# A change to a kernel

A Trainium2 kernel in raw Bass for eight cores. Each change is traced through the code before it is run; then its result is given, and at the end why.

## The inputs

From the reference program:

~~~python
kernel_name = 'mk_recurrent_d1_jaxref_2048_e7dc9e'
def setup_inputs(seed: int = 0):
    np.random.seed(seed)
    _w = jnp.asarray
    def _L0_attn_setup():
        import jax, jax.numpy as jnp
        import numpy as np
        import math
        DIM = 2048
        NUM_HEADS = 32
        HEAD_DIM = DIM // NUM_HEADS
        SEQ_LEN = 2048
        BATCH = 2
        ROPE_BASE = 10000.0
        def apply_rope(inputs, positions):
            head_dim = inputs.shape[-1]
            fraction = 2.0 * jnp.arange(head_dim // 2, dtype=inputs.dtype) / head_dim
            timescale = ROPE_BASE ** fraction
            sinusoid = positions[:, None] / timescale[None, None, :]
            sinusoid = sinusoid[..., None]
            sin = jnp.sin(sinusoid)
            cos = jnp.cos(sinusoid)
            first, second = jnp.split(inputs, 2, axis=-1)
            return jnp.concatenate([first * cos - second * sin, second * cos + first * sin], axis=-1)
        key = jax.random.key(seed)
        ks = jax.random.split(key, 9)
        s = 0.02
        inp = {'x': jax.random.normal(ks[0], (BATCH, SEQ_LEN, DIM), dtype=jnp.float32), 'wq_w': jax.random.normal(ks[1], (DIM, DIM), dtype=jnp.float32) * s, 'wq_b': jnp.zeros((DIM,), dtype=jnp.float32), 'wk_w': jax.random.normal(ks[2], (DIM, DIM), dtype=jnp.float32) * s, 'wk_b': jnp.zeros((DIM,), dtype=jnp.float32), 'wv_w': jax.random.normal(ks[3], (DIM, DIM), dtype=jnp.float32) * s, 'wv_b': jnp.zeros((DIM,), dtype=jnp.float32), 'wo_w': jax.random.normal(ks[4], (DIM, DIM), dtype=jnp.float32) * s, 'wo_b': jnp.zeros((DIM,), dtype=jnp.float32)}
        return inp
    _L0_attn_in = _L0_attn_setup()
    def _L0_ffn_setup():
        import jax, jax.numpy as jnp
        import numpy as np
        EPS = 1e-08
        def _quantize(w):
            gamma = jnp.mean(jnp.abs(w))
            return jnp.clip(jnp.round(w / (gamma + EPS)), -1.0, 1.0)
        def _bitlinear(x, w):
            return jnp.matmul(x, _quantize(w).T)
        key = jax.random.key(seed)
        k1, k2, k3, k4 = jax.random.split(key, 4)
        d, h = (2048, 5632)
        x = jax.random.normal(k1, (4, 2048, d), dtype=jnp.float32)
        w1 = jax.random.normal(k2, (h, d), dtype=jnp.float32)
        w2 = jax.random.normal(k3, (h, d), dtype=jnp.float32)
        w3 = jax.random.normal(k4, (d, h), dtype=jnp.float32)
        return {'x': x, 'w1': w1, 'w2': w2, 'w3': w3}
    _L0_ffn_in = _L0_ffn_setup()
    _d = {
        "L0_attn_x": _L0_attn_in["x"],
        "L0_attn_wq_w": _L0_attn_in["wq_w"],
        "L0_attn_wq_b": _L0_attn_in["wq_b"],
        "L0_attn_wk_w": _L0_attn_in["wk_w"],
        "L0_attn_wk_b": _L0_attn_in["wk_b"],
        "L0_attn_wv_w": _L0_attn_in["wv_w"],
        "L0_attn_wv_b": _L0_attn_in["wv_b"],
        "L0_attn_wo_w": _L0_attn_in["wo_w"],
        "L0_attn_wo_b": _L0_attn_in["wo_b"],
        "L0_ffn_w1": _L0_ffn_in["w1"],
        "L0_ffn_w2": _L0_ffn_in["w2"],
        "L0_ffn_w3": _L0_ffn_in["w3"],
    }
    _x0 = _d["L0_attn_x"]
    _d["L0_attn_x"] = jax.random.normal(jax.random.fold_in(jax.random.key(seed), 1), (8, 2048, 2048), dtype=_x0.dtype)
    del _x0
    return _d
~~~

## The kernel

This version passes the check below. Parts that the changes do not touch are left out, as marked.

~~~python
import contextlib
import numpy as np
import ml_dtypes
import concourse.bass as bass
import concourse.mybir as mybir
from concourse.bass_utils import run_bass_kernel_spmd
F32 = mybir.dt.float32
BF16 = mybir.dt.bfloat16
AF = mybir.ActivationFunctionType
ALU = mybir.AluOpType
AX = mybir.AxisListType
ESZ = {F32: 4, BF16: 2}
class Cfg:
    def __init__(self, L=2048, NH=32, H=5632):
        self.L = L
        self.NH = NH
        self.HD = 64
        self.D = NH * self.HD
        self.H = H
        self.LT = L // 128
        self.DT = self.D // 128
        self.HT = H // 128
        self.OC = self.D // 512
        self.QB = L // 512
class Region:
# ... lines 26 to 29 left out
        self.cur = 0
    def take(self, name, sh, dt):
        nb = (sh[1] * ESZ[dt] + 63) & ~63
        assert self.cur + nb <= self.size, f"{name}: region overflow {self.cur + nb} > {self.size}"
        t = self.nc.alloc_sbuf_tensor_at(name, sh, dt, offset=self.base + self.cur)
        self.cur += nb
        return t
    def reset(self):
        self.cur = 0
def build_nc(cfg: Cfg):
    L, D, H, NH = cfg.L, cfg.D, cfg.H, cfg.NH
    LT, DT, HT, OC, QB = cfg.LT, cfg.DT, cfg.HT, cfg.OC, cfg.QB
    nc = bass.Bass("TRN2", target_bir_lowering=False, detect_race_conditions=False)
    es = contextlib.ExitStack()
    x_in = nc.dram_tensor("x", [L, D], F32, kind="ExternalInput")
    w_in = {m: nc.dram_tensor(m, [D, D], F32, kind="ExternalInput") for m in ("wq", "wk", "wv", "wo")}
# ... lines 46 to 52 stand in the diff
    id_c = nc.dram_tensor("id_c", [128, 128], BF16, kind="ExternalInput")
    out_t = nc.dram_tensor("out", [L, D], F32, kind="ExternalOutput")
    wbf = {m: nc.dram_tensor(f"{m}_bf", [D, D], BF16, kind="Internal") for m in ("wq", "wk", "wv", "wo")}
    xnT_sc = nc.dram_tensor("xnT_sc", [D, L], BF16, kind="Internal")
# ... lines 57 to 81 stand in the diff
    RC = Region(nc, C_OFF, C_SZ)
    id_sb = SB("id_sb", [128, 128], BF16)
    ones_r = SB("ones_r", [1, 128], BF16)
    ones_rf = SB("ones_rf", [1, 128], F32)
# ... lines 86 to 93 stand in the diff
    th_t = SB("th_t", [1, 4], F32)
    thv = SB("thv", [128, 3], F32)
    nthv = SB("nthv", [128, 3], F32)
# ... lines 97 to 116 left out
    RB.cur = max(RB.cur, p1_end)
# ... lines 118 to 121 left out
    sqf = RB.take("sqf", [128, 512], BF16)
    rtmp2 = RB.take("rtmp2", [128, 512], BF16)
    wXT = [RC.take("wXT0", [128, DT * 512], BF16), RC.take("wXT1", [128, DT * 512], BF16)]
# ... lines 125 to 173 stand in the diff
        pstr = [PA("pstr0", [128, 1024], BF16), PA("pstr1", [128, 1024], BF16)]
# ... lines 175 to 187 left out
        ps5 = [PC("ps50", [128, 512]), PC("ps51", [128, 512])]
# ... lines 189 to 200 stand in the diff
    d_wxt = [SEM("d_wxt0"), SEM("d_wxt1")]
    d_bias = [SEM("d_bias0"), SEM("d_bias1")]
# ... lines 203 to 227 stand in the diff
    a_sd = SEM("a_ln_sqrt")
    p_tr = SEM("p_transposed")
    v_gr = SEM("v_gamma_reduced")
    v_th = SEM("v_threshold")
# ... lines 232 to 234 left out
    v_ro = SEM("v_rope")
# ... lines 236 to 245 stand in the diff
    p_sc = SEM("p_scores")
    a_ex = SEM("a_exp")
    v_mk = SEM("v_masked")
    p_cm = SEM("p_context")
    v_nv = SEM("v_normalised")
    p_bc = SEM("p_broadcast")
# ... lines 252 to 261 stand in the diff
    MAT = ("q", "k", "v")
# ... lines 263 to 272 stand in the diff
    for (n, qb, kt0) in TASKS:
        MK.append(MK[-1] + (2 if kt0 >= 4 * qb else 0))
# ... lines 275 to 277 left out
    for gi in range(2):
# ... lines 279 to 307 stand in the diff
        e.dma_start(out=sin_sb[:, :], in_=sin_c.ap()).then_inc(d_sin, 16)
        for gi in range(3 * OC):
            m, oc, wb = "w" + MAT[gi // OC], gi % OC, gi % 2
# ... lines 311 to 313 left out
            for dt in range(DT):
                e.dma_start(out=wXT[wb][:, dt * 512:(dt + 1) * 512],
                            in_=wbf[m].ap()[oc * 512:(oc + 1) * 512, dt * 128:(dt + 1) * 128],
                            transpose=True).then_inc(d_wxt[wb], 16)
# ... lines 318 to 327 left out
        for b in range(2):
            e.wait_ge(d_qkst[b], 16 * OC * LT)
# ... lines 330 to 336 left out
        for gi in range(NT + 2):
            if gi < NT and gi % 40 == 0 and gi // 40 + 1 < NH // 2:
                pm = gi // 40
# ... lines 340 to 363 stand in the diff
                e.wait_ge(p_o, LT * (oc - 1))
            for dt in range(DT):
                e.dma_start(out=woT[oc % 2][:, dt * 512:(dt + 1) * 512],
# ... lines 367 to 413 stand in the diff
                src, cw = gamma_src(j)
# ... lines 415 to 427 stand in the diff
                u = gi * LT + lt
# ... lines 429 to 446 left out
                    e.activation(sqf[:, :], qr[u % 2][:, :], AF.Square).then_inc(a_n2, 1)
# ... lines 448 to 456 stand in the diff
        e.wait_ge(v_nm, 9)
        for gi in range(NT + 2):
            if gi < NT:
                n, qb, kt0 = TASKS[gi]
                e.wait_ge(p_sc, gi + 1)
                if gi >= 3:
# ... lines 463 to 498 stand in the diff
                u = gi * LT + lt
                if gi == 0:
# ... lines 501 to 503 left out
                    for half in range(2):
                        if lt >= 1:
                            e.wait_ge(v_ln, LNS * (lt - 1) + 10 + half)
                        for j in range(8):
                            dt = half * 8 + j
                            ins = e.transpose(pstr[half][:, j * 128:(j + 1) * 128],
# ... lines 510 to 546 left out
        for gi in range(NT + 2):
            if gi < NT:
# ... lines 549 to 555 left out
                for j in range(2):
                    kt = kt0 + j
                    ins = e.matmul(psS[gi % 3][:, j * 512:(j + 1) * 512],
# ... lines 559 to 561 left out
            if gi >= 2:
# ... lines 563 to 572 left out
                for j in range(2):
                    kt = kt0 + j
                    vsl = bass.AP(VBUF, kt * (NH * 65) + n * 65, [[LT * NH * 65, 128], [1, 65]])
                    ins = e.matmul(psc[:, :], vsl, expb[g % 3][:, j * 512:(j + 1) * 512],
# ... lines 577 to 582 left out
        e.wait_ge(a_ex, NT)
        for oc in range(OC):
            for lt in range(LT):
# ... lines 586 to 589 left out
                if u >= 2:
                    e.wait_ge(v_o, u - 1)
                for dt in range(DT):
                    e.matmul(ps5[u % 2][:, :], CTX[:, dt * L + lt * 128:dt * L + lt * 128 + 128],
# ... lines 594 to 636 stand in the diff
                cw = gamma_src(j)[1]
# ... lines 638 to 655 stand in the diff
        e.memset(ones64[64:65, :], 1.0).then_inc(v_ms, 1)
# ... lines 657 to 659 left out
        for gi in range(3 * OC):
            oc = gi % OC
            for lt in range(LT):
# ... lines 663 to 728 left out
                else:
# ... lines 730 to 733 left out
                    vdst = bass.AP(VBUF, lt * (NH * 65) + oc * 8 * 65, [[LT * NH * 65, 128], [65, 8], [1, 64]])
                    e.wait_ge(p_mm, u + 1)
                    e.tensor_copy(vdst, pqkv[u % 3][:, :]).then_inc(v_vv, 1)
# ... lines 737 to 745 stand in the diff
                    if m >= 1:
                        e.wait_ge(v_th, 4 * m)
                    e.tensor_reduce(gacc[:, NGJ + m:NGJ + m + 1], gacc[:, GB[m]:GB[m + 1]],
                                    AX.X, ALU.add).then_inc(v_th, 1)
                    e.wait_ge(p_th, 2 * m + 1)
                    e.tensor_scalar(th_t[0:1, m:m + 1], pg[:, :], 0.5 / ne, 0.5e-8,
                                    ALU.mult, ALU.add).then_inc(v_th, 1)
                    e.wait_ge(p_th, 2 * m + 2)
                    e.tensor_copy(thv[:, m:m + 1], pb2[:, :]).then_inc(v_th, 1)
                    e.wait_ge(v_th, 4 * m + 3)
                    e.tensor_scalar_mul(nthv[:, m:m + 1], thv[:, m:m + 1], -1.0).then_inc(v_th, 1)
        for lt in range(LT):
# ... lines 758 to 776 left out
        for gi in range(NT + 2):
# ... lines 778 to 785 left out
            if gi >= 2:
                g = gi - 2
                n, qb, kt0 = TASKS[g]
                if kt0 + 2 == 4 * qb + 4:
                    q = n * QB + qb
                    e.wait_ge(p_cm, g + 1)
                    if q >= 1:
                        e.wait_ge(p_bc, q)
                    e.reciprocal(rcs[64:65, :], psc[64:65, :]).then_inc(v_nv, 1)
                    e.wait_ge(p_bc, q + 1)
                    if q >= 1:
                        e.wait_ge(v_nv, 3 * q)
                    e.tensor_copy(bcs[:, :], psbc[:, :]).then_inc(v_nv, 1)
                    e.wait_ge(v_nv, 3 * q + 2)
# ... lines 800 to 818 stand in the diff
                e.wait_ge(p_cm, NT)
# ... lines 820 to 871 stand in the diff
            oc = gi % OC
            if gi >= 2:
                e.wait_ge(p_mm, LT * (gi - 1))
            e.dma_start(out=bias_sl[gi % 2][0:1, :],
                        in_=b_in["b" + MAT[gi // OC]].ap()[0:1, oc * 512:(oc + 1) * 512]).then_inc(d_bias[gi % 2], 16)
            for lt in range(LT):
                u = gi * LT + lt
                if gi == 0:
                    e.wait_ge(v_ln, LNS * (lt + 1))
                    e.dma_start(out=bass.AP(xnT_sc, lt * 128, [[L, 128], [128 * L, DT], [1, 128]]),
                                in_=bass.AP(XNT, lt * 128, [[DT * L, 128], [L, DT], [1, 128]])).then_inc(d_xnt, 16)
                if gi < 2 * OC:
# ... lines 884 to 897 left out
                    e.tensor_tensor(tC, qeB, co, ALU.mult).then_inc(g_ro, 1)
                    e.tensor_tensor(tD, qeA, si, ALU.mult).then_inc(g_ro, 1)
# ... lines 900 to 903 left out
                    e.tensor_tensor(qrB, tC, tD, ALU.add).then_inc(g_ro, 1)
                    e.wait_ge(v_ro, 5 * u + 3)
                    e.wait_ge(g_ro, 3 * u + 3)
# ... lines 907 to 966 stand in the diff
        def _(e):
            sp_program(e)
        @block.scalar
        def _(e):
            act_program(e)
        @block.tensor
        def _(e):
            pe_program(e)
        @block.vector
        def _(e):
            dve_program(e)
        @block.gpsimd
        def _(e):
            pool_program(e)
    return nc
def make_consts(cfg: Cfg):
    L, NH, LT = cfg.L, cfg.NH, cfg.LT
# ... lines 984 to 991 left out
    sin_c = np.ascontiguousarray(
        sin.reshape(LT, 128, NH).transpose(1, 0, 2).reshape(128, LT * NH)
    ).astype(ml_dtypes.bfloat16)
# ... lines 995 to 1000 stand in the diff
    common = {
        "wq": np.ascontiguousarray(wq_, np.float32),
        "wk": np.ascontiguousarray(wk_, np.float32),
        "wv": np.ascontiguousarray(wv_, np.float32),
        "wo": np.ascontiguousarray(wo_, np.float32),
        "bq": np.ascontiguousarray(bq_, np.float32).reshape(1, -1),
# ... lines 1007 to 1015 stand in the diff
# ... lines 1016 to 1021 left out
def kernel(L0_attn_x, L0_attn_wq_w, L0_attn_wq_b, L0_attn_wk_w, L0_attn_wk_b,
           L0_attn_wv_w, L0_attn_wv_b, L0_attn_wo_w, L0_attn_wo_b,
           L0_ffn_w1, L0_ffn_w2, L0_ffn_w3):
    cfg = Cfg()
# ... lines 1026 to 1032 left out
~~~

## The check

Each version is built for the chip and then run in the instruction-level simulator with its race detector on. The run must end, and the outputs must be finite and agree with the reference within bounds. A version can fail by a data race, a semaphore race, a deadlock, NaN or inf, wrong values, a read of memory that it has not written, or a refusal by the build. The simulator fills memory that was never written with NaN and refuses most reads of bytes that still belong to an earlier tile. The race detector takes semaphore waits and drains, with what follows from them, as order. Queue order serves between TensorE's matmuls and transposes, except in the row-tile case below; on another engine it does not order a compute instruction's write after an earlier compute instruction's read, whatever the distance. It also counts as data races, when nothing orders them, two engines on one PSUM bank and 32-partition quadrant, reads included; two matmuls from different row tiles of one tiling mode into one bank and quadrant; and two Pool instructions in which different Q7 cores both read or both write the same 16 partitions, the cores being counted from each operand's start partition. A wait on an engine's compute instruction covers its earlier compute instructions. Most reads of SBUF or PSUM bytes last written under another tensor's name are refused, padding included.

## Change 1, to the kernel above

~~~diff
--- before.py
+++ after.py
@@ -46,7 +46,7 @@
     b_in = {m: nc.dram_tensor(m, [1, D], F32, kind="ExternalInput") for m in ("bq", "bk", "bv", "bo")}
     w1 = nc.dram_tensor("w1", [H, D], F32, kind="ExternalInput")
     w2 = nc.dram_tensor("w2", [H, D], F32, kind="ExternalInput")
-    w3 = nc.dram_tensor("w3", [D, H], F32, kind="ExternalInput")
+    w3 = nc.dram_tensor("w3", [H, D], F32, kind="ExternalInput")
     cos_c = nc.dram_tensor("cos_c", [128, LT * NH], BF16, kind="ExternalInput")
     sin_c = nc.dram_tensor("sin_c", [128, LT * NH], BF16, kind="ExternalInput")
     ut_c = nc.dram_tensor("ut_c", [128, 896], BF16, kind="ExternalInput")
@@ -57,25 +57,17 @@
     q_sc = nc.dram_tensor("q_sc", [L, D], BF16, kind="Internal")
     k_sc = nc.dram_tensor("k_sc", [L, D], BF16, kind="Internal")
     s_sc = nc.dram_tensor("s_sc", [L, D], BF16, kind="Internal")
-    w1q = nc.dram_tensor("w1q", [H, D], BF16, kind="Internal")
-    w2q = nc.dram_tensor("w2q", [H, D], BF16, kind="Internal")
-    w3q = nc.dram_tensor("w3q", [D, H], BF16, kind="Internal")
-    w1qT = nc.dram_tensor("w1qT", [H // 256, D * 256], BF16, kind="Internal")
-    w2qT = nc.dram_tensor("w2qT", [H // 256, D * 256], BF16, kind="Internal")
-    w3qT = nc.dram_tensor("w3qT", [D // 512, H * 512], BF16, kind="Internal")
+    hid_sc = nc.dram_tensor("hid_sc", [LT * 128, HT * 128], BF16, kind="Internal")
     def SB(n, sh, dt):
         return es.enter_context(nc.sbuf_tensor(n, sh, dt))
     def SEM(n):
         return es.enter_context(nc.semaphore(n))
-    TOP = nc.sbuf_top
+    C_SZ = 2 * DT * 1024 + 2 * (LT * NH * 2) + 2048
     A_SZ = DT * L * 2
-    B_SZ = max(HT * 1024 * 2, ((LT * NH * 65 * 2 + 63) & ~63) + 22528, 16 * D + 8 * H)
-    P4RC = H * 2 + 1024 + 1024 + 1792 + 6 * L * 2
-    C_SZ = max(max(2 * DT * 1024 + 2 * (LT * NH * 2) + 2048, P4RC) + 8192 + 4096 + 512,
-               3 * DT * 512 + 2048, 2 * HT * 512 + 8192)
-    A_OFF = TOP - A_SZ
-    B_OFF = A_OFF - B_SZ
-    C_OFF = B_OFF - C_SZ
+    B_SZ = A_SZ + 3 * 8192 + 4 * 4096
+    C_OFF = (nc.sbuf_top - C_SZ - A_SZ - B_SZ) // 64 * 64
+    A_OFF = C_OFF + C_SZ
+    B_OFF = A_OFF + A_SZ
     nc.sbuf_top = C_OFF
     RA = Region(nc, A_OFF, A_SZ)
     RB = Region(nc, B_OFF, B_SZ)
@@ -86,8 +78,7 @@
     ones_cf = SB("ones_cf", [128, 1], F32)
     GW = 1024
     NG1 = HT * (D // GW)
-    W3G = (H + GW - 1) // GW
-    NG3 = DT * W3G
+    NG3 = HT * (D // GW)
     NGJ = 2 * NG1 + NG3
     GB = [0, NG1, 2 * NG1, NGJ]
     gacc = SB("gacc", [128, NGJ + 4], F32)
@@ -125,49 +116,40 @@
     cos_sb = RC.take("cos_sb", [128, LT * NH], BF16)
     sin_sb = RC.take("sin_sb", [128, LT * NH], BF16)
     bias_sl = [RC.take("bias_sl0", [1, 512], BF16), RC.take("bias_sl1", [1, 512], BF16)]
-    RC.cur = max(RC.cur, P4RC)
-    dch = [RC.take("dch0", [128, 1024], F32), RC.take("dch1", [128, 1024], F32)]
-    q2a = RC.take("q2a", [128, 1024], BF16)
-    q2c = RC.take("q2c", [128, 1024], BF16)
     RA.reset()
     CTX = RA.take("CTX", [128, DT * L], BF16)
     RB.cur = vb_save
     expb = [RB.take(f"expb{i}", [128, 1024], BF16) for i in range(3)]
     RC.reset()
-    H2 = H // 2
-    rpb = [RC.take(f"rpb_{i}", [128, H2], BF16) for i in range(2)]
     rcs = RC.take("rcs", [128, 512], BF16)
     bcs = RC.take("bcs", [64, 512], BF16)
     ut_sb = RC.take("ut_sb", [128, 896], BF16)
     qtb = [RC.take(f"qtb{i}", [128, L], BF16) for i in range(3)]
     ktb = [RC.take(f"ktb{i}", [128, L], BF16) for i in range(3)]
-    W3W = H // 4
-    w3ch_rel = RB.cur
-    w3ch = RB.take("w3ch", [128, W3W], F32)
-    w3qa = RB.take("w3qa", [128, W3W], BF16)
-    w3qc = RB.take("w3qc", [128, W3W], BF16)
-    D2 = D // 2
-    rpb3 = [RB.take(f"rpb3_{i}", [128, D2], BF16) for i in range(2)]
-    RB.cur = 0
-    woT = [RB.take("woT0", [128, DT * 512], BF16), RB.take("woT1", [128, DT * 512], BF16)]
-    stile = [RB.take("st0", [128, 512], BF16), RB.take("st1", [128, 512], BF16)]
-    bias5 = [RB.take("bias5_0", [1, 512], BF16), RB.take("bias5_1", [1, 512], BF16)]
-    RA.reset()
-    RB.cur = 0
     RC.reset()
-    XNT2 = RA.take("XNT2", [128, DT * L], BF16)
-    HIDT = RB.take("HIDT", [128, HT * 1024], BF16)
-    w12b = [RC.take(f"w12b{i}", [128, DT * 256], BF16) for i in range(3)]
-    sgb = RC.take("sgb", [128, 256], BF16)
-    x2b = RC.take("x2b", [128, 256], BF16)
-    RC.cur = 0
-    w3b = [RC.take(f"w3b_{i}", [128, HT * 256], BF16) for i in range(2)]
-    RC.cur = max(RC.cur, 3 * ((DT * 512 + 63) & ~63) + 2 * 512)
-    gb6 = RC.take("gb6", [128, 256], BF16)
-    sob = [RC.take("sob0", [128, 256], BF16), RC.take("sob1", [128, 256], BF16)]
-    xob = [RC.take("xob0", [128, 256], F32), RC.take("xob1", [128, 256], F32)]
-    oub = [RC.take("oub0", [128, 256], F32), RC.take("oub1", [128, 256], F32)]
-    sgf6 = RC.take("sgf6", [128, 256], F32)
+    woT = [RC.take("woT0", [128, DT * 512], BF16), RC.take("woT1", [128, DT * 512], BF16)]
+    stile = [RC.take("st0", [128, 512], BF16), RC.take("st1", [128, 512], BF16)]
+    bias5 = [RC.take("bias5_0", [1, 512], BF16), RC.take("bias5_1", [1, 512], BF16)]
+    HH = HT // 2
+    w3a = [nc.alloc_sbuf_tensor_at(f"w3a{i}", [128, 1024], BF16,
+                                   offset=(A_OFF + i * 2048 if i < 32 else C_OFF + (i - 32) * 2048)) for i in range(HT)]
+    RC.cur = 12 * 2048
+    w3s = [RC.take(f"w3s{i}", [128, 512], F32) for i in range(2)]
+    hidb = [RC.take(f"hidb{i}", [128, 512], BF16) for i in range(4)]
+    sgb = [RC.take(f"sgb{i}", [128, 512], F32) for i in range(2)]
+    RB.reset()
+    XNT2 = RB.take("XNT2", [128, DT * L], BF16)
+    stg = [RB.take(f"stg{i}", [128, DT * 128], F32) for i in range(3)]
+    wb = [RB.take(f"wb{i}", [128, DT * 128], BF16) for i in range(4)]
+    RB.reset()
+    w3b = [RB.take(f"w3b{i}", [128, 1024], BF16) for i in range(32)]
+    hch = [RB.take(f"hch{i}", [128, HH * 128], BF16) for i in range(3)]
+    xob = RB.take("xob", [128, 1024], F32)
+    sob = RB.take("sob", [128, 1024], BF16)
+    RB.cur = A_SZ + 3 * 8192
+    w3b += [RB.take(f"w3b{i}", [128, 1024], BF16) for i in range(32, 40)]
+    RC.cur = 12 * 2048 + 2 * 2048
+    w3b += [RC.take(f"w3b{i}", [128, 1024], BF16) for i in range(40, HT)]
     with contextlib.ExitStack() as ps_a:
         def PA(n, sh, dt=F32):
             return ps_a.enter_context(nc.psum_tensor(n, sh, dt))
@@ -189,12 +171,12 @@
     with contextlib.ExitStack() as ps_d:
         def PD(n, sh):
             return ps_d.enter_context(nc.psum_tensor(n, sh, F32))
-        p61 = [PD(f"p61_{i}", [128, 512]) for i in range(2)]
-        p62 = [PD(f"p62_{i}", [128, 512]) for i in range(2)]
+        px1 = [PD(f"px1_{i}", [128, 512]) for i in range(4)]
+        px2 = [PD(f"px2_{i}", [128, 512]) for i in range(4)]
     with contextlib.ExitStack() as ps_e:
         def PE_(n, sh):
             return ps_e.enter_context(nc.psum_tensor(n, sh, F32))
-        p63 = [PE_(f"p63_{i}", [128, 2048]) for i in range(2)]
+        po = [PE_(f"po_{i}", [128, 1024]) for i in range(4)]
     d_id, d_cos, d_sin, d_ut = SEM("d_id"), SEM("d_cos"), SEM("d_sin"), SEM("d_ut")
     d_cast = {m: SEM("d_cast_" + m) for m in ("wq", "wk", "wv", "wo")}
     d_x = [SEM("d_x0"), SEM("d_x1")]
@@ -203,25 +185,19 @@
     d_gch = [SEM("d_gch0"), SEM("d_gch1")]
     d_xnt = SEM("d_xnt_st")
     d_qkst = [SEM("d_qkst0"), SEM("d_qkst1")]
-    d_dch = [SEM("d_dch0"), SEM("d_dch1")]
-    d_wqst = SEM("d_wqst")
-    d_rpb = [SEM("d_rpb0"), SEM("d_rpb1")]
-    d_rpst = [SEM("d_rpst0"), SEM("d_rpst1")]
-    d_w3ch = SEM("d_w3ch")
-    d_w3st = SEM("d_w3st")
-    d_rp3 = [SEM("d_rp30"), SEM("d_rp31")]
-    d_rp3st = [SEM("d_rp3st0"), SEM("d_rp3st1")]
     d_qt = [SEM(f"d_qt{i}") for i in range(3)]
     d_kt = [SEM(f"d_kt{i}") for i in range(3)]
     d_wo = [SEM("d_wo0"), SEM("d_wo1")]
     d_b5 = [SEM("d_b50"), SEM("d_b51")]
     d_sst = [SEM("d_sst0"), SEM("d_sst1")]
     d_xnt2 = SEM("d_xnt2")
-    d_w12 = [SEM(f"d_w12{i}") for i in range(3)]
-    d_w3b = [SEM("d_w3b0"), SEM("d_w3b1")]
-    d_xob = [SEM("d_xob0"), SEM("d_xob1")]
-    d_sob = [SEM("d_sob0"), SEM("d_sob1")]
-    d_out = [SEM("d_out0"), SEM("d_out1")]
+    d_stg = [SEM(f"d_stg{i}") for i in range(3)]
+    d_w3s = [SEM("d_w3s0"), SEM("d_w3s1")]
+    d_hst = [SEM(f"d_hid_st{i}") for i in range(4)]
+    d_hch = [SEM(f"d_hch{i}") for i in range(3)]
+    d_xob = SEM("d_xob")
+    d_sob = SEM("d_sob")
+    d_out = SEM("d_out")
     v_ms = SEM("v_memsets")
     v_ln = SEM("v_ln")
     a_sq = SEM("a_ln_square")
@@ -236,10 +212,6 @@
     g_ro = SEM("g_rope")
     a_n2 = SEM("a_qk_square")
     v_vv = SEM("v_v_evicted")
-    a_qa = SEM("a_w12_sign")
-    v_qt = SEM("v_w12_ternary")
-    a_w3 = SEM("a_w3_sign")
-    v_w3 = SEM("v_w3_ternary")
     v_nm = SEM("v_bound")
     p_nm = SEM("p_bound")
     a_nm = SEM("a_bound")
@@ -252,10 +224,12 @@
     p_o = SEM("p_oproj")
     v_o = SEM("v_oproj")
     p_f1, p_f2 = SEM("p_x1"), SEM("p_x2")
+    v_q = SEM("v_w12_ternary")
+    v_q3 = SEM("v_w3_ternary")
     a_sg = SEM("a_sigmoid")
-    v_x2 = SEM("v_x2")
     v_hd = SEM("v_hidden")
     p_w = SEM("p_down")
+    p_hc = SEM("p_hidden_read")
     a_g = SEM("a_silu")
     v_sg = SEM("v_gated")
     v_ou = SEM("v_out")
@@ -263,10 +237,6 @@
     invD = 1.0 / D
     LNS = 11
     NMS = 6 + LT
-    NQJ = 2 * HT * 2
-    NRP = 2 * DT * 2
-    NW3Q = DT * 4
-    NW3R = HT * 2
     TASKS = [(n, qb, kt0) for n in range(NH) for qb in range(QB) for kt0 in range(0, 4 * qb + 4, 2)]
     NT = len(TASKS)
     MK = [0]
@@ -279,29 +249,20 @@
         G_AFTER[gi] = min(30, NGJ - gj)
         gj += G_AFTER[gi]
     G_AFTER[2] = NGJ - gj
-    NEARLY = 10 * (3 * OC - 3)
-    BG = ([("quant", j) for j in range(NEARLY, NQJ)] + [("repack", r) for r in range(NRP)]
-          + [("w3q", k) for k in range(NW3Q)] + [("w3r", r) for r in range(NW3R)])
-    def background(tick):
-        if tick % 15:
-            return []
-        return BG[(tick // 15 - 1) * 8:(tick // 15) * 8]
-    assert (NT + 2) // 15 * 8 >= len(BG)
+    NW = 2 * HT
+    NU = HT * 4
+    NP = HT * 4
+    NN = 2 * LT
+    NK = 2 * NN
     def gamma_src(j):
-        if j < 2 * NG1:
-            wsrc = w1 if j < NG1 else w2
-            jj = j % NG1
-            return wsrc.ap()[(jj // 2) * 128:(jj // 2) * 128 + 128, (jj % 2) * GW:(jj % 2) * GW + GW], GW
-        jj = j - 2 * NG1
-        c0 = (jj % W3G) * GW
-        cw = min(GW, H - c0)
-        return w3.ap()[(jj // W3G) * 128:(jj // W3G) * 128 + 128, c0:c0 + cw], cw
-    def quant_slice(j, a, b):
-        t = a if j < NQJ // 2 else b
-        jj = j % (NQJ // 2)
-        return t.ap()[(jj // 2) * 128:(jj // 2) * 128 + 128, (jj % 2) * 1024:(jj % 2) * 1024 + 1024]
-    def w3_slice(k, t):
-        return t.ap()[(k // 4) * 128:(k // 4) * 128 + 128, (k % 4) * W3W:(k % 4) * W3W + W3W]
+        wsrc = (w1, w2, w3)[j // NG1]
+        jj = j % NG1
+        return wsrc.ap()[(jj // 2) * 128:(jj // 2) * 128 + 128, (jj % 2) * GW:(jj % 2) * GW + GW], GW
+    def w3_piece(j):
+        half, ht, q = j // (2 * HT), (j // 2) % HT, j % 2
+        return ht, half * 1024 + q * 512, (w3a, w3b)[half][ht][:, q * 512:(q + 1) * 512]
+    def out_slice(n, t):
+        return t.ap()[(n % LT) * 128:(n % LT) * 128 + 128, (n // LT) * 1024:(n // LT) * 1024 + 1024]
     def sp_program(e):
         e.dma_start(out=id_sb[:, :], in_=id_c.ap()).then_inc(d_id, 16)
         e.dma_start(out=cos_sb[:, :], in_=cos_c.ap()).then_inc(d_cos, 16)
@@ -340,24 +301,8 @@
                 if pm >= 2:
                     e.wait_ge(p_sc, (pm - 1) * 40)
                 qk_loads(pm + 1)
-            for kind, r in background(gi + 1):
-                if kind == "repack":
-                    mi, dt, hf = r // (2 * DT), (r // 2) % DT, r % 2
-                    e.wait_ge(d_wqst, 16 * (NQJ // 2) * (mi + 1))
-                    if r >= 2:
-                        e.wait_ge(d_rpst[r % 2], 16 * (r // 2))
-                    e.dma_start(out=rpb[r % 2][:, 0:H2],
-                                in_=(w1q, w2q)[mi].ap()[hf * H2:(hf + 1) * H2, dt * 128:(dt + 1) * 128],
-                                transpose=True).then_inc(d_rpb[r % 2], 16)
-                elif kind == "w3r":
-                    ht, hf = r // 2, r % 2
-                    e.wait_ge(d_w3st, 16 * NW3Q)
-                    if r >= 2:
-                        e.wait_ge(d_rp3st[r % 2], 16 * (r // 2))
-                    e.dma_start(out=rpb3[r % 2][:, 0:D2],
-                                in_=w3q.ap()[hf * D2:(hf + 1) * D2, ht * 128:(ht + 1) * 128],
-                                transpose=True).then_inc(d_rp3[r % 2], 16)
-        e.wait_ge(p_cm, NT)
+        e.wait_ge(v_nv, 3 * NH * QB)
+        e.wait_ge(p_bc, NH * QB)
         e.wait_ge(d_cast["wo"], 16)
         for oc in range(OC):
             if oc >= 2:
@@ -367,47 +312,59 @@
                             in_=wbf["wo"].ap()[oc * 512:(oc + 1) * 512, dt * 128:(dt + 1) * 128],
                             transpose=True).then_inc(d_wo[oc % 2], 16)
         e.wait_ge(d_xnt, 16 * LT)
-        e.wait_ge(p_o, OC * LT)
         for dt in range(DT):
             e.dma_start(out=XNT2[:, dt * L:(dt + 1) * L],
                         in_=xnT_sc.ap()[dt * 128:(dt + 1) * 128, :]).then_inc(d_xnt2, 16)
-        e.wait_ge(v_nv, 3 * NH * QB)
-        e.wait_ge(v_mk, MK[NT])
-        for b in range(2):
-            e.wait_ge(d_rpst[b], 16 * (NRP // 2))
-            e.wait_ge(d_rp3st[b], 16 * (NW3R // 2))
-        for lb in range(2):
-            for hc in range(HT // 2):
-                for k in range(2):
-                    i = (lb * (HT // 2) + hc) * 2 + k
-                    if i >= 3:
-                        e.wait_ge((p_f1, p_f2)[(i - 3) % 2], 4 * ((i - 3) // 2 + 1))
-                    if lb == 1 and hc == 0:
-                        e.wait_ge(p_w, 8)
-                    e.dma_start(out=w12b[i % 3][:, :],
-                                in_=bass.AP((w1qT, w2qT)[k], hc * (D * 256),
-                                            [[256, 128], [128 * 256, DT], [1, 256]])).then_inc(d_w12[i % 3], 16)
-            for ob2 in range(4):
-                y = lb * 4 + ob2
-                for h in range(2):
-                    if ob2 == 0:
-                        e.wait_ge(p_f1, 88 * (lb + 1))
-                        e.wait_ge(p_f2, 88 * (lb + 1))
-                        e.wait_ge(v_hd, 176 * (lb + 1))
-                    elif y >= 1:
-                        e.wait_ge(p_w, 2 * y)
-                    e.dma_start(out=w3b[h][:, :],
-                                in_=bass.AP(w3qT, ob2 * (H * 512) + h * (HT // 2) * 128 * 512,
-                                            [[512, 128], [128 * 512, HT // 2], [1, 512]])).then_inc(d_w3b[h], 16)
-                for ltq in range(2):
-                    for i8 in range(8):
-                        n = ((lb * 4 + ob2) * 2 + ltq) * 8 + i8
-                        lo = lb * 1024 + (ltq * 4 + i8 // 2) * 128
-                        ob = ob2 * 2 + i8 % 2
-                        if n >= 2:
-                            e.wait_ge(v_ou, n - 1)
-                        e.dma_start(out=xob[n % 2][:, :],
-                                    in_=x_in.ap()[lo:lo + 128, ob * 256:(ob + 1) * 256]).then_inc(d_xob[n % 2], 16)
+        def w12_load(i):
+            if i >= 3:
+                e.wait_ge(v_q, 2 * (i - 2))
+            e.dma_start(out=stg[i % 3][:, :],
+                        in_=(w1, w2)[i % 2].ap()[(i // 2) * 128:(i // 2) * 128 + 128, :]).then_inc(d_stg[i % 3], 16)
+        def w3_load(j):
+            ht, c0, _ = w3_piece(j)
+            if j >= 2:
+                e.wait_ge(v_q3, 2 * (j - 1))
+            e.dma_start(out=w3s[j % 2][:, :],
+                        in_=w3.ap()[ht * 128:(ht + 1) * 128, c0:c0 + 512]).then_inc(d_w3s[j % 2], 16)
+        def hid_load(k):
+            lt, half = (k // 2) % LT, k % 2
+            e.wait_ge(d_hst[lt // 4], 16 * (HH if k == 0 else HT))
+            if k < 3:
+                e.wait_ge(v_q, 2 * NW)
+            else:
+                e.wait_ge(p_hc, k - 2)
+            e.dma_start(out=hch[k % 3][:, :],
+                        in_=hid_sc.ap()[lt * 128:(lt + 1) * 128,
+                                        half * HH * 128:(half + 1) * HH * 128]).then_inc(d_hch[k % 3], 16)
+        for i in range(3):
+            w12_load(i)
+        e.wait_ge(p_o, OC * LT)
+        e.wait_ge(d_sst[0], 16 * (OC * LT // 2))
+        e.wait_ge(d_sst[1], 16 * (OC * LT // 2))
+        w3_load(0)
+        w3_load(1)
+        for ht in range(HT):
+            for k in range(2):
+                if 2 * ht + 3 + k < NW:
+                    w12_load(2 * ht + 3 + k)
+                w3_load(2 * ht + 2 + k)
+        for k in range(3):
+            hid_load(k)
+        for n in range(NN):
+            if n < LT:
+                for j in range(2 * HT + 2 + n * 6, min(2 * HT + 2 + n * 6 + 6, NP)):
+                    w3_load(j)
+            if n >= 1:
+                e.wait_ge(d_out, 16 * n)
+            else:
+                e.wait_ge(v_q, 2 * NW)
+            e.dma_start(out=xob[:, :], in_=out_slice(n, x_in)).then_inc(d_xob, 16)
+            if n >= 1:
+                e.wait_ge(v_sg, n)
+            e.dma_start(out=sob[:, :], in_=out_slice(n, s_sc)).then_inc(d_sob, 16)
+            for k in (2 * n + 3, 2 * n + 4):
+                if k < NK:
+                    hid_load(k)
     def act_program(e):
         def gamma_loads(j0, k):
             for j in range(j0, j0 + k):
@@ -415,13 +372,6 @@
                 if j >= 2:
                     e.wait_ge(v_gr, j - 1)
                 e.dma_start(out=gch[j % 2][:, 0:cw], in_=src).then_inc(d_gch[j % 2], 16)
-        def quant(j):
-            e.wait_ge(d_dch[j % 2], 16 * (j // 2 + 1))
-            e.wait_ge(v_th, 4 * (j // (NQJ // 2)) + 4)
-            if j >= 1:
-                e.wait_ge(v_qt, 2 * j)
-            e.activation(q2a[:, :], dch[j % 2][:, :], AF.Sign,
-                         bias=nthv[:, j // (NQJ // 2):j // (NQJ // 2) + 1]).then_inc(a_qa, 1)
         gj = 0
         for gi in range(3 * OC):
             for lt in range(LT):
@@ -448,9 +398,6 @@
             if gi < 3:
                 gamma_loads(gj, G_AFTER[gi])
                 gj += G_AFTER[gi]
-            else:
-                for j in range(10 * (gi - 3), 10 * (gi - 2)):
-                    quant(j)
         for i in range(2):
             e.wait_ge(v_nm, 3 + i)
             e.activation(mx[:, 2 + i:3 + i], mx[:, i:i + 1], AF.Sqrt).then_inc(a_nm, 1)
@@ -463,36 +410,38 @@
                     e.wait_ge(p_cm, gi - 2)
                 e.activation(expb[gi % 3][:, :], psS[gi % 3][:, :], AF.Exp,
                              bias=negm[:, n:n + 1], scale=0.125).then_inc(a_ex, 1)
-            for kind, k in background(gi + 1):
-                if kind == "quant":
-                    quant(k)
-                elif kind == "w3q":
-                    e.wait_ge(d_w3ch, 16 * (k + 1))
-                    if k >= 1:
-                        e.wait_ge(v_w3, 2 * k)
-                    e.activation(w3qa[:, :], w3ch[:, :], AF.Sign, bias=nthv[:, 2:3]).then_inc(a_w3, 1)
         for oc in range(OC):
             for lt in range(LT):
                 u = oc * LT + lt
                 e.wait_ge(v_o, u + 1)
                 e.dma_start(out=s_sc.ap()[lt * 128:(lt + 1) * 128, oc * 512:(oc + 1) * 512],
                             in_=stile[u % 2][:, :]).then_inc(d_sst[u % 2], 16)
-        for lb in range(2):
-            for f in range(88 * lb, 88 * lb + 88):
-                for sub in range(2):
-                    e.wait_ge(p_f1, f + 1)
-                    if 2 * f + sub >= 1:
-                        e.wait_ge(v_hd, 2 * f + sub)
-                    e.activation(sgb[:, :], p61[f % 2][:, sub * 256:sub * 256 + 256], AF.Sigmoid,
-                                 scale=0.5).then_inc(a_sg, 1)
-            for t in range(8 * lb, 8 * lb + 8):
-                for i8 in range(8):
-                    n = t * 8 + i8
-                    e.wait_ge(p_w, t + 1)
-                    if n >= 1:
-                        e.wait_ge(v_sg, n)
-                    e.activation(gb6[:, :], p63[t % 2][:, i8 * 256:i8 * 256 + 256], AF.Silu,
-                                 scale=0.5).then_inc(a_g, 1)
+        def hid_store(u):
+            ht, lb = u // 4, u % 4
+            e.wait_ge(v_hd, u + 1)
+            e.dma_start(out=bass.AP(hid_sc, lb * 4 * 128 * HT * 128 + ht * 128,
+                                    [[HT * 128, 128], [128 * HT * 128, 4], [1, 128]]),
+                        in_=hidb[lb][:, :].rearrange("p (a c) -> p a c", a=4)).then_inc(d_hst[lb], 16)
+        for u in range(NU):
+            e.wait_ge(p_f1, u + 1)
+            if u >= 2:
+                e.wait_ge(v_hd, u - 1)
+            else:
+                e.wait_ge(d_sst[u % 2], 16 * (OC * LT // 2))
+            e.activation(sgb[u % 2][:, :], px1[u % 4][:, :], AF.Sigmoid).then_inc(a_sg, 1)
+            if u >= 1:
+                hid_store(u - 1)
+        hid_store(NU - 1)
+        def out_store(n):
+            e.wait_ge(v_ou, n + 1)
+            e.dma_start(out=out_slice(n, out_t), in_=xob[:, :]).then_inc(d_out, 16)
+        for n in range(NN):
+            e.wait_ge(p_w, n + 1)
+            e.activation(po[n % 4][:, :], po[n % 4][:, :], AF.Silu).then_inc(a_g, 1)
+            if n >= 1:
+                out_store(n - 1)
+        out_store(NN - 1)
+        e.wait_ge(d_out, 16 * NN)
     def pe_program(e):
         for gi in range(3 * OC):
             for lt in range(LT):
@@ -594,43 +543,41 @@
                              woT[oc % 2][:, dt * 512:(dt + 1) * 512], start=(dt == 0), stop=False)
                 e.matmul(ps5[u % 2][:, :], ones_r[:, :], bias5[oc % 2][0:1, :],
                          start=False, stop=True).then_inc(p_o, 1)
-        for lb in range(2):
-            for f in range(88 * lb, 88 * lb + 88):
-                hc, htl, ls = f // 4, (f // 2) % 2, f % 2
-                lo = lb * 1024 + ls * 512
-                if f == 0:
-                    e.wait_ge(d_xnt2, 16 * DT)
-                    e.wait_ge(v_o, OC * LT)
-                if f == 88:
-                    e.wait_ge(a_g, 64)
-                for k, (pp, sem) in enumerate(((p61, p_f1), (p62, p_f2))):
-                    i = hc * 2 + k
-                    if f % 4 == 0:
-                        e.wait_ge(d_w12[i % 3], 16 * (i // 3 + 1))
-                    if f % 88 >= 2:
-                        e.wait_ge(v_hd, 2 * (f - 1))
-                    for dt in range(DT):
-                        ins = e.matmul(pp[f % 2][:, :],
-                                       w12b[i % 3][:, dt * 256 + htl * 128:dt * 256 + htl * 128 + 128],
-                                       XNT2[:, dt * L + lo:dt * L + lo + 512],
-                                       start=(dt == 0), stop=(dt == DT - 1))
-                    ins.then_inc(sem, 1)
-            for t in range(8 * lb, 8 * lb + 8):
-                y, ltq = t // 2, t % 2
-                e.wait_ge(v_hd, 176 * (lb + 1))
-                if t >= 2:
-                    e.wait_ge(a_g, 8 * (t - 1))
-                for h in range(2):
-                    e.wait_ge(d_w3b[h], 16 * (y + 1))
-                    for htl in range(HT // 2):
-                        ht = h * (HT // 2) + htl
-                        for lt4 in range(4):
-                            ltl = ltq * 4 + lt4
-                            ins = e.matmul(p63[t % 2][:, lt4 * 512:(lt4 + 1) * 512],
-                                           HIDT[:, ht * 1024 + ltl * 128:ht * 1024 + ltl * 128 + 128],
-                                           w3b[h][:, htl * 512:(htl + 1) * 512],
-                                           start=(ht == 0), stop=(ht == HT - 1))
-                ins.then_inc(p_w, 1)
+        e.wait_ge(d_xnt2, 16 * DT)
+        e.wait_ge(v_o, OC * LT)
+        for u in range(NU):
+            ht, lb = u // 4, u % 4
+            for k, (pp, sem) in enumerate(((px1, p_f1), (px2, p_f2))):
+                i = 2 * ht + k
+                if lb == 0:
+                    e.wait_ge(v_q, 2 * (i + 1))
+                if u >= 4:
+                    e.wait_ge(v_hd, u - 3)
+                for dt in range(DT):
+                    ins = e.matmul(pp[u % 4][:, :], wb[i % 4][:, dt * 128:(dt + 1) * 128],
+                                   XNT2[:, dt * L + lb * 512:dt * L + (lb + 1) * 512],
+                                   start=(dt == 0), stop=(dt == DT - 1))
+                ins.then_inc(sem, 1)
+        e.wait_ge(v_hd, NU)
+        for n in range(NN):
+            if n == LT:
+                e.wait_ge(v_q3, 2 * NP)
+            elif n == 0:
+                e.wait_ge(v_q3, NP)
+            if n >= 4:
+                e.wait_ge(v_ou, n - 3)
+            for half in range(2):
+                k = 2 * n + half
+                e.wait_ge(d_hch[k % 3], 16 * (k // 3 + 1))
+                for h in range(HH):
+                    ht = half * HH + h
+                    for c in range(2):
+                        ins = e.matmul(po[n % 4][:, c * 512:(c + 1) * 512],
+                                       hch[k % 3][:, h * 128:(h + 1) * 128],
+                                       (w3a, w3b)[n // LT][ht][:, c * 512:(c + 1) * 512],
+                                       start=(ht == 0), stop=(ht == HT - 1))
+                ins.then_inc(p_hc, 1)
+            e.nop().then_inc(p_w, 1)
     def dve_program(e):
         def gamma_reduce(j0, k):
             for j in range(j0, j0 + k):
@@ -638,18 +585,6 @@
                 e.wait_ge(d_gch[j % 2], 16 * (j // 2 + 1))
                 e.tensor_reduce(gacc[:, j:j + 1], gch[j % 2][:, 0:cw], AX.X, ALU.add,
                                 apply_absolute_value=True).then_inc(v_gr, 1)
-        def quant(j):
-            m = j // (NQJ // 2)
-            e.wait_ge(d_dch[j % 2], 16 * (j // 2 + 1))
-            if j >= 1:
-                e.wait_ge(d_wqst, 16 * j)
-            e.wait_ge(v_th, 4 * m + 4)
-            e.tensor_scalar(q2c[:, :], dch[j % 2][:, :], nthv[:, m:m + 1], 2.0,
-                            ALU.is_ge, ALU.mult).then_inc(v_qt, 1)
-            e.wait_ge(a_qa, j + 1)
-            e.wait_ge(v_qt, 2 * j + 1)
-            e.scalar_tensor_tensor(q2c[:, :], q2c[:, :], -1.0, q2a[:, :],
-                                   ALU.add, ALU.add).then_inc(v_qt, 1)
         e.memset(ones_r[:, :], 1.0).then_inc(v_ms, 1)
         e.memset(ones_rf[:, :], 1.0).then_inc(v_ms, 1)
         e.memset(ones_cf[:, :], 1.0).then_inc(v_ms, 1)
@@ -737,9 +672,6 @@
             if gi < 3:
                 gamma_reduce(gj, G_AFTER[gi])
                 gj += G_AFTER[gi]
-            else:
-                for j in range(10 * (gi - 3), 10 * (gi - 2)):
-                    quant(j)
             if gi == 2:
                 for m, ne in enumerate((H * D, H * D, D * H)):
                     e.wait_ge(v_gr, NGJ)
@@ -800,19 +732,6 @@
                     e.tensor_tensor(CTX[(n % 2) * 64:(n % 2) * 64 + 64,
                                         (n // 2) * L + qb * 512:(n // 2) * L + (qb + 1) * 512],
                                     psc[0:64, :], bcs[:, :], ALU.mult).then_inc(v_nv, 1)
-            for kind, k in background(gi + 1):
-                if kind == "quant":
-                    quant(k)
-                elif kind == "w3q":
-                    e.wait_ge(d_w3ch, 16 * (k + 1))
-                    if k >= 1:
-                        e.wait_ge(d_w3st, 16 * k)
-                    e.tensor_scalar(w3qc[:, :], w3ch[:, :], nthv[:, 2:3], 2.0,
-                                    ALU.is_ge, ALU.mult).then_inc(v_w3, 1)
-                    e.wait_ge(a_w3, k + 1)
-                    e.wait_ge(v_w3, 2 * k + 1)
-                    e.scalar_tensor_tensor(w3qc[:, :], w3qc[:, :], -1.0, w3qa[:, :],
-                                           ALU.add, ALU.add).then_inc(v_w3, 1)
         for u in range(OC * LT):
             e.wait_ge(p_o, u + 1)
             if u == 0:
@@ -820,52 +739,56 @@
             if u >= 2:
                 e.wait_ge(d_sst[u % 2], 16 * (u // 2))
             e.tensor_copy(stile[u % 2][:, :], ps5[u % 2][:, :]).then_inc(v_o, 1)
-        for lb in range(2):
-            for f in range(88 * lb, 88 * lb + 88):
-                ht, ls = (f // 2) % HT, f % 2
-                for sub in range(2):
-                    k = 2 * f + sub
-                    e.wait_ge(p_f2, f + 1)
-                    if k >= 1:
-                        e.wait_ge(v_hd, k)
-                    e.tensor_scalar_mul(x2b[:, :], p62[f % 2][:, sub * 256:sub * 256 + 256],
-                                        0.5).then_inc(v_x2, 1)
-                    if k == 0:
-                        e.wait_ge(d_sst[0], 16 * (OC * LT // 2))
-                        e.wait_ge(d_sst[1], 16 * (OC * LT // 2))
-                        e.wait_ge(d_rp3st[0], 16 * (NW3R // 2))
-                        e.wait_ge(d_rp3st[1], 16 * (NW3R // 2))
-                        e.wait_ge(p_o, OC * LT)
-                    if lb == 1 and f == 88:
-                        e.wait_ge(p_w, 8)
-                    e.wait_ge(a_sg, k + 1)
-                    e.wait_ge(v_x2, k + 1)
-                    e.tensor_mul(HIDT[:, ht * 1024 + ls * 512 + sub * 256:ht * 1024 + ls * 512 + sub * 256 + 256],
-                                 sgb[:, :], x2b[:, :]).then_inc(v_hd, 1)
-            for n in range(64 * lb, 64 * lb + 64):
-                e.wait_ge(a_g, n + 1)
-                e.wait_ge(d_sob[n % 2], 16 * (n // 2 + 1))
-                if n >= 1:
-                    e.wait_ge(v_ou, n)
-                e.tensor_mul(sgf6[:, :], gb6[:, :], sob[n % 2][:, :]).then_inc(v_sg, 1)
-                e.wait_ge(d_xob[n % 2], 16 * (n // 2 + 1))
-                e.wait_ge(v_sg, n + 1)
-                if n >= 2:
-                    e.wait_ge(d_out[n % 2], 16 * (n // 2))
-                e.tensor_add(oub[n % 2][:, :], sgf6[:, :], xob[n % 2][:, :]).then_inc(v_ou, 1)
+        def w12_quant(i):
+            k = i % 2
+            e.wait_ge(d_stg[i % 3], 16 * (i // 3 + 1))
+            if i >= 4:
+                e.wait_ge((p_f1, p_f2)[k], 4 * (i // 2 - 1))
+            e.tensor_scalar(wb[i % 4][:, :], stg[i % 3][:, :], nthv[:, k:k + 1], 1.0,
+                            ALU.is_ge, ALU.subtract).then_inc(v_q, 1)
+            e.wait_ge(v_q, 2 * i + 1)
+            e.scalar_tensor_tensor(wb[i % 4][:, :], stg[i % 3][:, :], thv[:, k:k + 1], wb[i % 4][:, :],
+                                   ALU.is_gt, ALU.add).then_inc(v_q, 1)
+        def w3_quant(j):
+            dst = w3_piece(j)[2]
+            e.wait_ge(d_w3s[j % 2], 16 * (j // 2 + 1))
+            e.tensor_scalar(dst, w3s[j % 2][:, :], nthv[:, 2:3], 1.0,
+                            ALU.is_ge, ALU.subtract).then_inc(v_q3, 1)
+            e.wait_ge(v_q3, 2 * j + 1)
+            e.scalar_tensor_tensor(dst, w3s[j % 2][:, :], thv[:, 2:3], dst,
+                                   ALU.is_gt, ALU.add).then_inc(v_q3, 1)
+        e.wait_ge(v_th, 12)
+        w12_quant(0)
+        w12_quant(1)
+        e.wait_ge(p_o, OC * LT)
+        e.wait_ge(d_sst[0], 16 * (OC * LT // 2))
+        e.wait_ge(d_sst[1], 16 * (OC * LT // 2))
+        for u in range(NU):
+            ht, lb = u // 4, u % 4
+            e.wait_ge(p_f2, u + 1)
+            e.wait_ge(a_sg, u + 1)
+            if u >= 4:
+                e.wait_ge(d_hst[lb], 16 * ht)
+            e.tensor_tensor(hidb[lb][:, :], sgb[u % 2][:, :], px2[u % 4][:, :], ALU.mult).then_inc(v_hd, 1)
+            if lb < 2:
+                if 2 * ht + 2 + lb < NW:
+                    w12_quant(2 * ht + 2 + lb)
+            else:
+                w3_quant(2 * ht + lb - 2)
+        for b in range(4):
+            e.wait_ge(d_hst[b], 16 * HT)
+        e.wait_ge(p_f2, NU)
+        for n in range(NN):
+            if n < LT:
+                for j in range(2 * HT + n * 6, min(2 * HT + n * 6 + 6, NP)):
+                    w3_quant(j)
+            e.wait_ge(a_g, n + 1)
+            e.wait_ge(d_sob, 16 * (n + 1))
+            e.tensor_tensor(po[n % 4][:, :], po[n % 4][:, :], sob[:, :], ALU.mult).then_inc(v_sg, 1)
+            e.wait_ge(d_xob, 16 * (n + 1))
+            e.wait_ge(v_sg, n + 1)
+            e.tensor_tensor(xob[:, :], po[n % 4][:, :], xob[:, :], ALU.add).then_inc(v_ou, 1)
     def pool_program(e):
-        def quant_load(j):
-            if j >= 2:
-                e.wait_ge(a_qa, j - 1)
-                e.wait_ge(v_qt, 2 * (j - 2) + 1)
-            e.dma_start(out=dch[j % 2][:, :], in_=quant_slice(j, w1, w2)).then_inc(d_dch[j % 2], 16)
-        def quant(j):
-            if j == 0:
-                quant_load(0)
-            if j + 1 < NQJ:
-                quant_load(j + 1)
-            e.wait_ge(v_qt, 2 * j + 2)
-            e.dma_start(out=quant_slice(j, w1q, w2q), in_=q2c[:, :]).then_inc(d_wqst, 16)
         for m in ("wq", "wk", "wv", "wo"):
             e.dma_start(out=wbf[m].ap(), in_=w_in[m].ap()).then_inc(d_cast[m], 16)
         for gi in range(3 * OC):
@@ -907,60 +830,13 @@
                     dst = q_sc if gi < OC else k_sc
                     e.dma_start(out=dst.ap()[lt * 128:(lt + 1) * 128, oc * 512:(oc + 1) * 512],
                                 in_=q_r[:, :]).then_inc(d_qkst[u % 2], 16)
-            if gi >= 3:
-                for j in range(10 * (gi - 3), 10 * (gi - 2)):
-                    quant(j)
-        e.wait_ge(v_nm, 9)
-        for gi in range(NT + 2):
-            for kind, k in background(gi + 1):
-                if kind == "quant":
-                    quant(k)
-                elif kind == "repack":
-                    mi, dt, hf = k // (2 * DT), (k // 2) % DT, k % 2
-                    e.wait_ge(d_rpb[k % 2], 16 * (k // 2 + 1))
-                    e.dma_start(out=bass.AP((w1qT, w2qT)[mi], dt * 128 * 256 + hf * (H2 // 256) * (D * 256),
-                                            [[256, 128], [D * 256, H2 // 256], [1, 256]]),
-                                in_=bass.AP(rpb[k % 2], 0, [[H2, 128], [256, H2 // 256], [1, 256]])
-                                ).then_inc(d_rpst[k % 2], 16)
-                elif kind == "w3q":
-                    if k >= 1:
-                        e.wait_ge(a_w3, k)
-                        e.wait_ge(v_w3, 2 * k - 1)
-                    e.dma_start(out=w3ch[:, :], in_=w3_slice(k, w3)).then_inc(d_w3ch, 16)
-                    e.wait_ge(v_w3, 2 * k + 2)
-                    e.dma_start(out=w3_slice(k, w3q), in_=w3qc[:, :]).then_inc(d_w3st, 16)
-                else:
-                    ht, hf = k // 2, k % 2
-                    e.wait_ge(d_rp3[k % 2], 16 * (k // 2 + 1))
-                    e.dma_start(out=bass.AP(w3qT, ht * 128 * 512 + hf * (D2 // 512) * (H * 512),
-                                            [[512, 128], [H * 512, D2 // 512], [1, 512]]),
-                                in_=bass.AP(rpb3[k % 2], 0, [[D2, 128], [512, D2 // 512], [1, 512]])
-                                ).then_inc(d_rp3st[k % 2], 16)
-        e.wait_ge(p_cm, NT)
+        e.wait_ge(v_nv, 3 * NH * QB)
+        e.wait_ge(p_bc, NH * QB)
         for oc in range(OC):
             if oc >= 2:
                 e.wait_ge(p_o, LT * (oc - 1))
             e.dma_start(out=bias5[oc % 2][0:1, :],
                         in_=b_in["bo"].ap()[0:1, oc * 512:(oc + 1) * 512]).then_inc(d_b5[oc % 2], 16)
-        def out_slice(n, t):
-            lb, ob2, ltq, i8 = n // 64, (n // 16) % 4, (n // 8) % 2, n % 8
-            lo = lb * 1024 + (ltq * 4 + i8 // 2) * 128
-            ob = ob2 * 2 + i8 % 2
-            return t.ap()[lo:lo + 128, ob * 256:(ob + 1) * 256]
-        def out_store(n):
-            e.wait_ge(v_ou, n + 1)
-            e.dma_start(out=out_slice(n, out_t), in_=oub[n % 2][:, :]).then_inc(d_out[n % 2], 16)
-        e.wait_ge(d_sst[0], 16 * (OC * LT // 2))
-        e.wait_ge(d_sst[1], 16 * (OC * LT // 2))
-        for n in range(128):
-            if n >= 2:
-                e.wait_ge(v_sg, n - 1)
-            e.dma_start(out=sob[n % 2][:, :], in_=out_slice(n, s_sc)).then_inc(d_sob[n % 2], 16)
-            if n >= 1:
-                out_store(n - 1)
-        out_store(127)
-        e.wait_ge(d_out[0], 16 * 64)
-        e.wait_ge(d_out[1], 16 * 64)
     with nc.allow_low_precision(reason="bf16 transposes and bf16 staging by design"), \
          nc.Block() as block:
         @block.sync
@@ -995,6 +871,9 @@
     ut = (np.arange(896)[None, :] >= 384 + np.arange(128)[:, None]).astype(ml_dtypes.bfloat16)
     ident = np.eye(128, dtype=ml_dtypes.bfloat16)
     return cos_c, sin_c, ut, ident
+def up_layout(cfg, w):
+    w = np.asarray(w, np.float32).reshape(cfg.HT, 128, cfg.DT, 128)
+    return np.ascontiguousarray(w.transpose(0, 3, 2, 1)).reshape(cfg.H, cfg.D)
 def make_in_maps(cfg, x_all, wq_, bq_, wk_, bk_, wv_, bv_, wo_, bo_, w1_, w2_, w3_,
                  n_cores):
     cos_c, sin_c, ut, ident = make_consts(cfg)
@@ -1007,9 +886,9 @@
         "bk": np.ascontiguousarray(bk_, np.float32).reshape(1, -1),
         "bv": np.ascontiguousarray(bv_, np.float32).reshape(1, -1),
         "bo": np.ascontiguousarray(bo_, np.float32).reshape(1, -1),
-        "w1": np.ascontiguousarray(w1_, np.float32),
-        "w2": np.ascontiguousarray(w2_, np.float32),
-        "w3": np.ascontiguousarray(w3_, np.float32),
+        "w1": up_layout(cfg, w1_),
+        "w2": up_layout(cfg, w2_),
+        "w3": np.ascontiguousarray(np.asarray(w3_, np.float32).T),
         "cos_c": cos_c, "sin_c": sin_c, "ut_c": ut, "id_c": ident,
     }
     xs = np.ascontiguousarray(np.asarray(x_all, np.float32))
~~~

### Trace

1. Hunks in order.
- `w3` becomes [H, D]. The scratch tensors `w1q` to `w3qT` go and `hid_sc` [2048, 5632] comes.
- Region sizes and order change: C is lowest, then A, then B.
- `NG3` becomes 88 and `NGJ` 264.
- Region tiles: `rcs`, `bcs`, `ut_sb`, `qtb`, `ktb` start at C+0. `woT`, `stile`, `bias5` move to C. New tiles are `w3a`, `w3s`, `hidb`, `sgb`, `XNT2` (in B), `stg`, `wb`, `w3b`, `hch`, `xob`, `sob`.
- PSUM: `px1`/`px2` take 4+4 banks and `po` takes 4×2 banks.
- Semaphores: `v_q`, `v_q3`, `d_stg`, `d_w3s`, `d_hst`, `d_hch`, `p_hc` are added, and the background ones are removed.
- SP: background work goes; `w12_load`, `w3_load`, `hid_load` and the `xob`/`sob` loads come.
- ACT: quant goes; sigmoid, hidden store, Silu and output store come.
- PE: new up and down loops, with a trailing `nop`.
- DVE: ternary quantisation, hidden product and output.
- Pool: background and output work go.
- Host: `up_layout`, and `w3` transposed.

2. Space. `C_SZ` = 32768 + 2048 + 2048 = 36864. `A_SZ` = 65536. `B_SZ` = 65536 + 24576 + 16384 = 106496. The total is 208896. Before: A 65536, B max(90112, 89088, 77824) = 90112, C max(52480, 26624, 53248) = 53248, again 208896. `gacc` shrinks from 276 to 268 columns, 32 B less. No growth, apart from rounding to 64 B. The space question closes.

3. Region fills.
- C, projection: 32768 + 2048 + 2048 = 36864, exact.
- C, attention: 3840 + 24576 = 28416.
- C, output projection: `woT` 0–32768, `st0` 32768–33792, `st1` 33792–34816, `bias5` 34816–36864.
- C, up projection: `w3a32..43` 0–24576, `w3s` 24576–28672, `hidb0..3` 28672–32768, `sgb0` 32768–34816, `sgb1` 34816–36864.
- B: `XNT2` 0–65536, `stg` to 90112, `wb` to 106496. Later `w3b0..31` lie over `XNT2`, `hch` 65536–82432, `xob` to 86528, `sob` to 88576, and `w3b32..39` at 90112–106496.
- `w3b40..43` take C 28672–36864. All asserts hold.

4. Is `woT` written over live attention tiles? SP waits `v_nv` 384 and `p_bc` 128. The last `v_nv` comes at gi = NT+1, after the last mask on DVE, so it covers readers of `ut_sb` and `bcs`. `p_bc` 128 is a PE instruction after the last score matmul, so it covers `qtb`, `ktb` and `rcs`. Closed by those two waits.

5. `XNT2` over VBUF and `stg0` over `expb`: before these loads SP passed `e.wait_ge(p_o, LT * (oc - 1))` at oc = 3, so `p_o` ≥ 32. Every context matmul on PE precedes that. The mask writes of `expb` precede `v_nv` 384. Closed.

6. Up-projection hand-offs. `w12_load(3)` waits `v_q` 2, that is quant(0). quant(3) runs at u = 1, and load 3 is issued before `w3_load(2)`, which needs `v_q3` ≥ 2 from u = 2. No cycle. quant(4) at u = 4 waits `p_f1` ≥ 4, which u = 0..3 give. The last, quant(87), runs at ht = 42, lb = 1 and waits `p_f2` 4·42 = 168 = u 0..167, done. `wb[i % 4]` is safe.

7. First trip of ACT, u = 0: `e.wait_ge(p_f1, u + 1)`, `e.wait_ge(d_sst[u % 2], 16 * (OC * LT // 2))`, then a write of `sgb[0]`. `sgb0` is [128, 512] F32, 2048 B, at C 32768–34816. It covers both `st0` and `st1`. The wait at u = 0 is on `d_sst[0]` only. Is the last reader of `st1` ordered? That reader is the store DMA of u = 63, which increments `d_sst[1]` to 512.
- ACT issued that DMA, but issuing is not completion. The Trainium skill's page "DMA: Bandwidth & Descriptors" says the ordering available is the completion semaphore.
- Through `d_sst[0]` = 512: that is store 62, issued before store 63, so it says nothing of 63.
- Through `p_f1` ≥ 1: PE waited `d_xnt2`, `v_o` 64 and `v_q` ≥ 2. `v_o` 64 is DVE's write of `st1`, before the store. `v_q` 2 comes from `w12_quant(0)`, which stands before DVE's own `d_sst` waits; DVE's last wait on `d_sst[1]` before it is 16·31. `XNT2` and `stg` loads 0–2 are issued by SP before its `d_sst` waits.
- PE's wait `v_q` ≥ 4 for k = 1 is met by `w12_quant(1)`, also before DVE's waits, and follows the `p_f1` increment anyway.
So nothing orders the ACT write of 33792–34816 after the DMA read of `st1`. The suspicion stands: a data race.

8. `sgb[1]` at u = 1 lies over `bias5`, read by PE before `p_o` 64. The `d_sst[1]` wait there guards bytes that `sgb1` does not share. This confirms a pairing by index that the 2048 B tile breaks.

9. `hidb` and `w3s` lie over `woT1`. DVE and SP wait `p_o` 64 and both `d_sst`. Closed.

10. Hidden store and reload: `hid_store` waits `v_hd`, and `hidb` reuse waits `d_hst[lb]` 16·ht. `hid_load` waits all 44 stores, or 22 for k = 0, which reads ht 0..21 only. With `d_hst[0]` ≥ 352, stores of one lb are already serialised by the `hidb[lb]` reuse wait, so the count is sound.

11. Down projection. `w3b` writes follow `p_f2` NU and all `d_hst`; `hch`, `xob` and `sob` follow `v_q` 176. Pieces 88..175 are done 6 per n within 15 trips, before PE's n = 16 wait for 352. SP's load 101 at n = 1 needs quant(99), which DVE does at n = 1. No cycle.

12. `e.nop().then_inc(p_w, 1)` is all that ACT waits for before it touches `po[n % 4]`. The PSUM page of the Trainium skill says a trailing nop's increment is no completion signal. The check's own rule says a wait on an engine's compute instruction covers its earlier compute instructions; it does not say so of a nop. This stays a second, less certain race.

13. Values: ternary is (w ≥ −t) − 1 + (w > t), at unit scale, so dropping the 0.5 factors is consistent. `up_layout` places d on partitions per 128 block, matching `wb` columns. DVE products take one PSUM input each. Nothing wrong here.

14. Weighing: no build refusal or cycle was found. The race of step 7 is unordered on every schedule and comes before the down projection. The nop hand-off, if counted, falls in the same class. The forecast is a data race between ACT's first sigmoid write and the last `st1` store.

Verdict before the run: it fails with a data race (chance of passing: 7 in 100).

### Result

The version failed with a data race.

~~~text
RaceCondition: Single-core race (core 0)
WRITE(sgb0_134) without proper synchronization with prior op READ(st1_81) that updates d_sst1 to 512, but this WRITE only waited on d_sst1 >= 496. The prior op is SDMA packets on HWDGE queue of Activation (qActDynamicHW) engines 0,1,2,3,4,5,6,7,8,9,10,11,12,13,14,15 (#327 on engine 0).
Prior Instruction I-4986 : ACT DMACopy out=[dt.bfloat16@s_sc_set+3933696:[[2048, 128], [1, 512]]] in=[dt.bfloat16@st1_81_set:[[512, 128], [1, 512]]] queue=qActDynamicHW mode=Copy oob_is_err=True cce_op=AluOpType.bypass single_packet=False ant_dge_precooked=True  update:S[d_sst1]+=16
Current Instruction I-4989 : ACT Activation out=[dt.float32@sgb0_134_set:[[512, 128], [1, 512]]] in=[dt.float32@px1_0_set:[[512, 128], [1, 512]], 0, 1, 0] func=ActivationFunctionType.Sigmoid  update:S[a_sigmoid]++1
~~~

## Trying a fix

Step 7 found this race: `sgb0` covers `st1`, but ACT at u = 0 waits only on `d_sst[0]`. The message's 512 is the last `st1` store's count on `d_sst1`; its 496 is the highest count ordered before the sigmoid. ACT has to wait for both stores. Step 12's nop hand-off is mended too.

~~~diff
--- before.py
+++ after.py
@@ -428,5 +428,6 @@
                 e.wait_ge(v_hd, u - 1)
             else:
-                e.wait_ge(d_sst[u % 2], 16 * (OC * LT // 2))
+                e.wait_ge(d_sst[0], 16 * (OC * LT // 2))
+                e.wait_ge(d_sst[1], 16 * (OC * LT // 2))
             e.activation(sgb[u % 2][:, :], px1[u % 4][:, :], AF.Sigmoid).then_inc(a_sg, 1)
             if u >= 1:
@@ -437,5 +438,5 @@
             e.dma_start(out=out_slice(n, out_t), in_=xob[:, :]).then_inc(d_out, 16)
         for n in range(NN):
-            e.wait_ge(p_w, n + 1)
+            e.wait_ge(p_hc, 2 * n + 2)
             e.activation(po[n % 4][:, :], po[n % 4][:, :], AF.Silu).then_inc(a_g, 1)
             if n >= 1:
@@ -578,5 +579,4 @@
                                        start=(ht == 0), stop=(ht == HT - 1))
                 ins.then_inc(p_hc, 1)
-            e.nop().then_inc(p_w, 1)
     def dve_program(e):
         def gamma_reduce(j0, k):
~~~

Both store semaphores reach 512 before `sgb0` is written, and all the stores are issued earlier by ACT, so the wait cannot block a producer. For the output, `p_hc` at 2n + 2 is raised by the last matmul of `po[n % 4]`, two increments per n. No tile moves and no space changes. The remaining risk is a fault in the down projection that the first message hid; recounting its loads and waits shows none. Chance of passing: 85 in 100.

The patched version passed the check.

The run confirms that the first sigmoid now follows both last stores; it was not on a chip. The patch cures the race and gives up only the overlap of that sigmoid with the last `st1` store. At u = 1 both waits repeat those of u = 0 and order nothing new. No run tested the `p_hc` hunk alone, so the runs do not show whether the check needs it. The line `p_w = SEM("p_down")` is now unused and could go.

## Why change 1 failed

The deciding rule is in the Trainium skill's page "DMA: Bandwidth & Descriptors": only the full completion semaphore shows that a DMA has finished, and issue does not. Before the change, `st0` and `st1` lay in region B under `HIDT`, and DVE waited for both `d_sst` before its first write there; `sgb` lay in region C. A chip is exposed too: a late store would put sigmoid bytes into `s_sc`, though the first matmul group may usually hide that (likely, not run).

The trace in hindsight. Step 7 decided it, with the right tiles, the missing `d_sst[1]` wait and the last covered count.

Step 4 leans partly on left-out PE lines for where `p_bc` is raised.

The runs do not settle step 12: the first stopped before the down projection, and the patched version no longer has the nop. The PSUM page of the Trainium skill calls a trailing nop's increment no completion signal, so on a chip that hand-off is a fault. In the patched version ACT waits `e.wait_ge(p_hc, 2 * n + 2)`, raised by the matmul itself. The checker's view of the nop hand-off remains untested.

To carry over. When a tile is laid over a retired double buffer, compare byte ranges and order the first write after the last access of every half it covers, by a wait on its completion or by a chain of waits that follows from it. A wait chosen by `u % 2` may guard only one half, and a larger tile may span both.
